# A change to a kernel

A Trainium2 kernel in raw Bass. Each change is traced through the code before it is run; then its result is given, and at the end why.

## The inputs

From the reference program:

~~~python
kernel_name = 'mk_hybrid_d2_jaxref_r8_8602c6'
~~~

The reference program's inputs, by name, type and shape:

~~~text
L0_attn_a_x: float32 [1, 2048, 128]
L0_attn_a_Wq: float32 [128, 512]
L0_attn_a_Wk: float32 [128, 512]
L0_attn_a_Wv: float32 [128, 128]
L0_attn_a_Wg: float32 [128, 128]
L0_attn_a_Wgk1: float32 [128, 16]
L0_attn_a_Wgk2: float32 [16, 512]
L0_attn_a_bgk2: float32 [512]
L0_attn_a_Wo: float32 [128, 128]
L0_attn_a_gnw: float32 [32]
L0_attn_b_Lambda: float32 [64]
L0_attn_b_log_dt: float32 [1]
L0_attn_b_B: float32 [64, 128]
L0_attn_b_C: float32 [128, 64]
L0_attn_b_D: float32 [128]
L0_ffn_w1_w: float32 [512, 128]
L0_ffn_w1_s: float32 [512]
L0_ffn_w2_w: float32 [512, 128]
L0_ffn_w2_s: float32 [512]
L0_ffn_h1_w: float32 [512, 512]
L0_ffn_h1_s: float32 [512]
L0_ffn_h2_w: float32 [512, 512]
L0_ffn_h2_s: float32 [512]
L0_ffn_w3_w: float32 [128, 512]
L0_ffn_w3_s: float32 [128]
L1_attn_a_W_dkv: float32 [128, 32]
L1_attn_a_W_uk: float32 [32, 512]
L1_attn_a_W_uv: float32 [32, 512]
L1_attn_a_W_dq: float32 [128, 64]
L1_attn_a_W_uq: float32 [64, 512]
L1_attn_a_W_qr: float32 [64, 256]
L1_attn_a_W_kr: float32 [128, 32]
L1_attn_a_W_out: float32 [512, 128]
L1_attn_a_idx_wq: float32 [128, 256]
L1_attn_a_idx_wk: float32 [128, 64]
L1_attn_a_idx_w: float32 [4]
L1_attn_a_raw_delta: float32 [16]
L1_attn_b_W_q: float32 [128, 128]
L1_attn_b_b_q: float32 [128]
L1_attn_b_W_k: float32 [128, 128]
L1_attn_b_b_k: float32 [128]
L1_attn_b_W_v: float32 [128, 128]
L1_attn_b_b_v: float32 [128]
L1_attn_b_W_o: float32 [128, 128]
L1_attn_b_b_o: float32 [128]
L1_ffn_w_gate: int32 [384, 128]
L1_ffn_w_up: int32 [384, 128]
L1_ffn_w_down: int32 [128, 384]
~~~

## The kernel

This version passes the check below. Parts that the changes do not touch are left out, as marked.

~~~python
from contextlib import ExitStack
import numpy as np
import concourse.bass as bass
from concourse import mybir
F32 = mybir.dt.float32
I32 = mybir.dt.int32
U32 = mybir.dt.uint32
ALU = mybir.AluOpType
ACT = mybir.ActivationFunctionType
P = 128
T = 2048
C = 512
NCH = T // C
NT = T // P
EPS_LN = 1e-5
LN0 = 2
STORES_K, STORES_Q = 16, 96
EPS_LIN = 1e-6
GH, GDK, GDV, GCHUNK = 4, 128, 32, 64
NH, DR, DC, DCQ, DH = 8, 32, 32, 64, 64
NIH = 4
KTOP, LW = 96, 64
JG = KTOP - LW
# ... lines 24 to 27 left out
WIN = LW + GQ
# ... lines 29 to 36 left out
NM2 = HID2 // P
LH, LDK = 16, 8
def shape_tables():
    f32 = np.float32
    t = {}
    t["ident"] = np.eye(P, dtype=f32)
    t["center"] = (np.eye(P) - 1.0 / P).astype(f32)
    t["mean_all"] = np.full((P, P), 1.0 / P, f32)
    same = np.arange(P)[:, None] // GDV == np.arange(P)[None, :] // GDV
    t["mean_head"] = (same / GDV).astype(f32)
# ... lines 47 to 53 stand in the diff
    t["cols"] = cols
    half = DR // 2
    theta = 1.0 / 10000.0 ** (2.0 * np.arange(half) / DR)
    pos = np.arange(T)
    q_g = theta[:, None] * pos[None, :]
    q_l = theta[:, None] * (pos + np.maximum(pos - (LW - 1), 0))[None, :]
    for name, a in (("qg", q_g), ("ql", q_l)):
        t["cos_" + name] = np.tile(np.cos(a), (NH, 1)).astype(f32)
        t["sin_" + name] = np.tile(np.sin(a), (NH, 1)).astype(f32)
    c, s = np.cos(q_g), np.sin(q_g)
    t["key_rope"] = np.concatenate([c, c, -s, s]).astype(f32)
    a = (LW + np.arange(JG))[:, None] * theta[None, :]
    row = np.concatenate([np.cos(a), np.cos(a), -np.sin(a), np.sin(a), np.ones((JG, DC))], axis=1)
    t["rank_rope"] = np.tile(row, (P // JG, 1)).astype(f32)
    r = np.arange(P)
    tq, q = r % QD, r // (NH * QD) * QD + r % QD
    own = (np.arange(P) // JG)[None, :] == tq[:, None]
    x = np.arange(WIN)[None, :]
    near = (x >= 1 + q[:, None]) & (x <= LW + q[:, None])
    first = np.broadcast_to(x < LW, (P, WIN))
    t["score_mask"] = np.where(np.concatenate([own, near], 1), 0, NEG).astype(f32)
    t["score_mask_first"] = np.where(np.concatenate([own, first], 1), 0, NEG).astype(f32)
    p, s = np.arange(P)[:, None], np.arange(KTOP)[None, :]
    past, local = s <= p - LW, (s <= p) & (s > p - LW)
    local = local | ((p < LW) & (s < LW))
    t["index_mask_first"] = np.where(local, LOWEST, np.where(past, 0, NEG)).astype(f32)
    t["index_mask"] = np.where(np.arange(P)[None, :] <= p, 0, LOWEST).astype(f32)
# ... lines 81 to 88 left out
class Steps:
    def __init__(self, eng, sem):
        self.eng, self.sem, self.base, self.loop, self.k = eng, sem, 0, 0, 0
    def enter(self, i, per):
        self.loop, self.k = i * per, 0
    def leave(self, per, times):
        assert self.k == per, (self.k, per)
        self.base, self.loop, self.k = self.base + per * times, 0, 0
    def did(self, ins):
        self.k += 1
        ins.then_inc(self.sem, 1)
        self.eng.wait_ge(self.sem, self.base + self.loop + self.k)
def hybrid_kernel(nc, d, out):
    with ExitStack() as ctx:
        def sem(name):
            return ctx.enter_context(nc.semaphore(name))
# ... lines 105 to 109 left out
        bank = [bank2[i // 2][:, (i % 2) * C:(i % 2) * C + C] for i in range(8)]
        x = sb("x", [P, T])
        xn = sb("xn", [P, T])
# ... lines 113 to 116 left out
        ident, center, mean_all, mean_head = load("ident"), load("center"), load("mean_all"), load("mean_head")
        same_head, gla_mask, scan_keep, cols = load("same_head"), load("gla_mask"), load("scan_keep"), load("cols")
# ... lines 119 to 121 left out
        eps_col, one_col = cols[:, 0:1], cols[:, 1:2]
        gWv, gWg, gWo, Wgk1, Wgk2 = (load(n) for n in ("gWv", "gWg", "gWo", "Wgk1", "Wgk2"))
        bgk2, gnw = load("bgk2"), load("gnw")
# ... lines 125 to 132 left out
        arena = sb("arena", [P, ARENA])
        at = [0]
        def part(*shape, parts=P):
            n = int(np.prod(shape))
            assert at[0] + n <= ARENA, (at[0], n)
            v = arena[0:parts, at[0]:at[0] + n]
            at[0] += n
            if len(shape) == 2:
                v = v.rearrange("p (a b) -> p a b", a=shape[0])
            return v
# ... lines 143 to 155 stand in the diff
        a_exp, a_dt, a_neg, a_dec, carry = (part(1, parts=64) for _ in range(5))
        keep, states = part(C, parts=64), part(T, parts=64)
        at[0] = LAYER
        KL, ki = part(T, parts=ROW), part(T)
        qi = part(2, T)
        Muv = part(NH, P, parts=DC)
        TOPK = at[0]
        WuqT, WukT = part(NH, DCQ, parts=DH), part(NH, DC, parts=DH)
        WuvT, Wout = part(NH, DC, parts=DH), part(NH, P, parts=DH)
        Mq = part(NH * DC, parts=DCQ)
        key_rope = part(C, parts=2 * DR)
        rope_tab = part(4, C)
        cq, raw, rows = part(C, parts=DCQ), part(C, parts=ROW), part(4, ROW)
        k_abs = part(C, parts=2 * DR)
        q_abs, mu = part(2, C), part(2, C)
        rot = part(4, C)
        rot_t = part(2, C)
        qt_sb = part(2, C)
        at[0] = TOPK
        I_s = part(2, T)
        relu = part(4, C)
        top8 = part(JG)
        idx_f = part(JG)
        G = [part(P // 4, ROW) for _ in range(2)]
        QL_in, QG_in = part(NH, P, parts=ROW), part(NH, P, parts=ROW)
        QL, QG = part(NG, P, parts=ROW), part(NG, P, parts=ROW)
        Vloc = [part(NG, DC, parts=WIN) for _ in range(2)]
# ... lines 183 to 190 left out
        at[0] = LAYER
# ... lines 192 to 196 left out
        lq = part(C)
        den, rden, lo = part(C), part(C), part(C)
        at[0] = LAYER
        ia = part(NM2, C)
        gate_i, up_i, down_i = (sb(n, [P, HID2], I32) for n in ("gate_i", "up_i", "down_i"))
        idx_u = sb("idx_u", [P, JG], U32)
        idx_T = sb("idx_T", [P, NT, P // 4], U32)
        key_table = dram("key_table", (T, ROW))
        q_rot = {n: dram("q_" + n, (2, P, T)) for n in ("l", "g")}
        q_lat = dram("q_lat", (NH * DC, T))
        (s_tab, s_gla, s_ssm, s_ffn, s_tk, s_lin, s_int) = (
            sem("loaded_" + n) for n in ("tables", "gla", "ssm", "ffn", "topk", "lin", "int"))
        x_loaded, x_ready = sem("x_loaded"), sem("x_ready")
        ln_centered, ln_squared, ln_var, ln_sd, ln_applied = (
            sem("ln_" + n) for n in ("centered", "squared", "var", "sd", "applied"))
        dve_step, act_step, pool_step, pe_step = sem("dve_step"), sem("act_step"), sem("pool_step"), sem("pe_step")
        LOADS = {
            s_tab: ["ident", "center", "mean_all", "cols"],
            s_gla: ["gWv", "gWg", "gWo", "Wgk1", "Wgk2", "bgk2", "gnw", "mean_head", "gla_mask", "scan_keep"],
            s_ffn: ["w1", "w2", "h1", "h2", "w3", "w1s", "w2s", "h1s", "h2s", "w3s"],
            s_ssm: ["lam", "log_dt", "sBT", "sCT", "sD"],
            s_tk: ["Wkeys", "Wdq", "Wqr1", "Wqr2", "Wiq", "Wik", "iw", "rank_rope", "score_mask",
                   "score_mask_first", "index_mask", "index_mask_first"],
            s_lin: ["lWqT", "lWkvT", "lWoT", "lbq", "lbkv", "lbo", "same_head", "decay_col", "ones_row"],
# ... lines 221 to 234 stand in the diff
        (t_w, t_wm, t_wc, t_wdone, t_cq, t_cqs, t_raw, t_kln, t_rawd, t_kl, t_rows, t_rowss, t_iq, t_iqs, t_qp,
         t_qln, t_rot, t_qlat, t_qlats, t_tab) = (
            sem("topk_" + n) for n in (
                "weights", "merged", "merged_copied", "setup_done", "cq", "cq_copied", "raw_keys", "key_log",
                "keys_ready", "local_keys", "key_rows", "key_rows_copied", "index_proj", "index_copied",
                "query_proj", "query_log", "rotated", "q_latent", "q_latent_copied", "rope_tables"))
        t_store_k, t_store_q = sem("topk_keys_stored"), sem("topk_queries_stored")
        (i_s, i_relu, i_used, i_done, i_perm, i_idx) = (
            sem("index_" + n) for n in ("scores", "relu", "relu_used", "picked", "permuted", "ready"))
        gathered = [[sem(f"gathered{b}_{g}") for g in range(NG)] for b in range(2)]
        q_loaded, a_q = sem("queries_loaded"), sem("queries_regrouped")
        v_loaded = [sem(f"local_values_loaded{b}") for b in range(2)]
        (a_rot, a_gt, a_gts, a_s, a_max, a_exp_s, a_pt, a_pts, a_pv, a_pn, a_otc, a_y, a_x) = (
            sem("attn_" + n) for n in (
                "rows_rotated", "rows_turned", "rows_turned_copied", "scores", "max", "probs", "probs_turned",
                "probs_copied", "values", "probs_normed", "out_copied", "projected",
                "added"))
        (l_q, l_qr, l_qf, l_xs, l_kv, l_kvs, l_KV, l_KVa, l_W, l_nd, l_o, l_y, l_in) = (
            sem("lin_" + n) for n in (
                "q", "q_relu", "q_features", "chunk_staged", "kv", "kv_features", "outer", "outer_added",
                "weights_ready", "num_den", "normed", "projected", "decay_loaded"))
        n_w, n_up, n_silu, n_gated, n_down = (
            sem("int_" + n) for n in ("weights_ready", "up", "silu", "gated", "down"))
        stored = sem("stored")
        ATTN_LAG = NG
        PICK_SLOTS = NG * NT - 6
# ... lines 261 to 268 left out
        SUMS = [[((i, "sum", u), w + 60) for u, (_, w, _) in enumerate(index_units(i))] for i in range(NT)] + [[]]
        PICKS = [[((i, "mask", 0), 190)] +
# ... lines 271 to 283 left out
        for i in range(NT):
            end = start + cost(SUMS[i + 1] + PICKS[i]) / per_slot
# ... lines 286 to 297 left out
        L_GLA, L_FFN0, L_SSM, L_FFN1, L_TOPK, L_INT0, L_LIN, L_INT1 = range(8)
        def chunk(a, c):
            return a[:, bass.ds(c * C, C)]
        block = ctx.enter_context(nc.Block())
        @block.sync
        def _(sp):
            sp.dma_start(x[:, :], d["xT"]).then_inc(x_loaded, 16)
            for s, names in LOADS.items():
                for n in names:
                    sp.dma_start(LOAD[n][:], d[n]).then_inc(s, 16)
                if s is s_gla:
                    sp.dma_start(gWq, d["gWq"]).then_inc(s, 16)
                    sp.dma_start(gWk, d["gWk"]).then_inc(s, 16)
            for n, dst in (("gate_i", gate_i), ("up_i", up_i), ("down_i", down_i)):
                sp.dma_start(dst[:], d[n]).then_inc(s_int, 16)
            sp.wait_ge(x_ready, 4 * L_TOPK + 4)
            for n, dst in (("WuqT", WuqT), ("WukT", WukT), ("WuvT", WuvT), ("Wout", Wout)):
                sp.dma_start(dst, d[n]).then_inc(t_w, 16)
            with sp.Fori(0, NCH) as c:
                sp.wait_ge(t_rot, c + 1)
                for k, n in enumerate(("cos_ql", "sin_ql", "cos_qg", "sin_qg")):
                    sp.dma_start(rope_tab[:, k, :], chunk(d[n], c)).then_inc(t_tab, 16)
                sp.dma_start(key_rope, chunk(d["key_rope"], c)).then_inc(t_tab, 16)
                sp.wait_ge(t_rowss, c + 1)
                sp.dma_start(key_table[bass.ds(c * C, C), :].rearrange("(b p) r -> p b r", p=P), rows)\
                    .then_inc(t_store_k, 16)
                sp.wait_ge(t_qlats, 2 * c + 2)
                for k in range(2):
                    sp.dma_start(chunk(q_lat[k * P:k * P + P, :], c), qt_sb[:, k, :]).then_inc(t_store_q, 16)
                sp.wait_ge(t_rot, c + 2)
                for k, n in enumerate("llgg"):
                    sp.dma_start(chunk(q_rot[n][k % 2], c), rot[:, k, :]).then_inc(t_store_q, 16)
            sp.wait_ge(t_store_q, STORES_Q * (NCH + 1))
            sp.wait_ge(t_store_k, STORES_K * (NCH + 1))
            sp.wait_ge(t_rot, NCH + 1)
            for i in range(NT):
# ... lines 334 to 336 left out
                half = DR // 2
                for dst, n in ((QL_in, "l"), (QG_in, "g")):
                    for r in range(4):
                        src = q_rot[n][r % 2][:, i * P:(i + 1) * P].rearrange("(h f) t -> f h t", f=half)
                        sp.dma_start(dst[r * half:(r + 1) * half], src).then_inc(q_loaded, 16)
# ... lines 342 to 348 left out
            sp.wait_ge(x_ready, 4 * L_LIN + 4)
            sp.dma_start(decay_row, d["decay_row"]).then_inc(l_in, 16)
            with sp.Fori(0, NCH) as c:
                sp.wait_ge(x_ready, 4 * L_INT1 + 5 + c)
                sp.dma_start(chunk(out, c), chunk(x, c)).then_inc(stored, 16)
            sp.wait_ge(stored, 16 * NCH)
        @block.gpsimd
        def _(pool):
            pool.wait_ge(t_store_k, STORES_K * (NCH + 1))
            pool.wait_ge(t_rot, NCH + 1)
            for i in range(NT):
# ... lines 360 to 363 left out
                for q in range(P // 4):
                    pool.indirect_dma_start(
                        out=G[b][:, q, :], out_offset=None, in_=key_table,
                        in_offset=bass.IndirectOffsetOnAxis(ap=idx_T[:, i, q:q + 1], axis=0),
                    ).then_inc(gathered[b][q // 4], 16)
        @block.tensor
        def _(pe):
            def mm(out_, lhsT, rhs, start=True, stop=True, **kw):
                return pe.matmul(out_, lhsT, rhs, start=start, stop=stop, **kw)
            def layer_norm(k):
                with pe.Fori(0, 2) as r:
                    for u in range(2):
                        n = 4 * k + r * 2 + u
                        pe.wait_ge(x_ready, n + 1)
                        pe.wait_ge(ln_applied, LN0 + n - 1)
                        mm(bank[4 + u], center[:], chunk(x, r * 2 + u)).then_inc(ln_centered, 1)
                    for u in range(2):
                        pe.wait_ge(ln_squared, 4 * k + r * 2 + u + 1)
# ... lines 382 to 433 stand in the diff
                    n = 4 * k + c
                    pe.wait_ge(ln_applied, LN0 + 4 * layer + 1 + c)
                    pe.wait_ge(x_ready, 4 * layer + 4 + c)
                    for m in range(NM):
                        if m >= 2:
                            pe.wait_ge(f_gated, 4 * n + m - 1)
                        mm(bank[2 * (m % 2)], w1[:, m * P:m * P + P], chunk(xn, c))
                        mm(bank[2 * (m % 2) + 1], w2[:, m * P:m * P + P], chunk(xn, c)).then_inc(f_up, 1)
                    pe.wait_ge(f_gated, 4 * n + NM)
# ... lines 443 to 455 left out
            def ssm():
                pe.wait_ge(s_ssm, N_SSM)
                with pe.Fori(0, NCH) as c:
                    pe.wait_ge(ln_applied, LN0 + 4 * L_SSM + 1 + c)
                    pe.wait_ge(x_ready, 4 * L_SSM + 4 + c)
                    mm(bank[0][0:64, :], sBT[:], chunk(xn, c)).then_inc(ss_u, 1)
                    pe.wait_ge(ss_x, c + 1)
                    mm(bank[1], sCT[:], chunk(states, c)).then_inc(ss_y, 1)
            def topk_setup():
                pe.wait_ge(s_tk, N_TK)
                pe.wait_ge(t_w, 64)
                pe.wait_ge(x_ready, 4 * L_TOPK + 4)
# ... lines 468 to 473 left out
                pe.wait_ge(ln_applied, LN0 + 4 * L_TOPK + 4)
                with pe.Fori(0, NCH) as c:
                    pe.wait_ge(t_rot, c + 1)
                    mm(bank[0][0:DCQ, :], Wdq[:], chunk(xn, c)).then_inc(t_cq, 1)
                    mm(bank[1][0:ROW, :], Wkeys[:], chunk(xn, c)).then_inc(t_raw, 1)
                    mm(bank[2], Wiq[:, 0:P], chunk(xn, c))
                    mm(bank[3], Wiq[:, P:2 * P], chunk(xn, c))
                    mm(bank[4], Wik[:], chunk(xn, c)).then_inc(t_iq, 1)
# ... lines 482 to 496 left out
            def index_scores(i, k):
# ... lines 498 to 501 left out
                lo_ = 64 * (h % 2)
                mm(bank[6 + u % 2][:, 0:w], qi[lo_:lo_ + 64, h // 2, i * P:(i + 1) * P],
                   ki[lo_:lo_ + 64, s0:s0 + w]).then_inc(i_s, 1)
            def index_turn(i):
                pe.wait_ge(i_done, i + 1)
                bank5_free((i_idx, i + 1))
                for tq in range(4):
                    last = mm(bank[5][JG * tq:JG * tq + JG, 256:256 + P // 4], idx_f, ident[:, tq:P:4],
                              tile_position=(0, JG * tq), skip_group_check=True)
# ... lines 511 to 518 left out
            def scores(n):
# ... lines 520 to 554 left out
            def topk():
                pe.wait_ge(t_rot, NCH + 1)
# ... lines 557 to 574 left out
                pe.wait_ge(a_x, NT)
            def int_ffn(layer, k):
                pe.wait_ge(n_w, 3)
                with pe.Fori(0, NCH) as c:
                    n = 4 * k + c
                    pe.wait_ge(ln_applied, LN0 + 4 * layer + 1 + c)
                    pe.wait_ge(x_ready, 4 * layer + 4 + c)
                    for m in range(NM2):
# ... lines 583 to 585 left out
                        mm(bank[2 * (m % 2) + 1], up_w[:, m * P:m * P + P], chunk(xn, c)).then_inc(n_up, 1)
# ... lines 587 to 590 left out
            def linear_attention():
                pe.wait_ge(s_lin, N_LIN)
                pe.wait_ge(ln_applied, LN0 + 4 * L_LIN + 4)
                with pe.Fori(0, NCH) as c:
                    pe.wait_ge(l_KVa, c + 1)
                    mm(bank[0], lWqT[:], chunk(xn, c)).then_inc(l_q, 1)
# ... lines 597 to 607 left out
                with pe.Fori(0, NCH) as c:
                    pe.wait_ge(x_ready, 4 * L_LIN + 4 + c)
                    mm(bank[0], KVm, chunk(qf, c))
                    mm(bank[1], Den, chunk(qf, c)).then_inc(l_nd, 1)
# ... lines 612 to 632 left out
        def _(act):
            steps = Steps(act, act_step)
            fn = nc.scalar.activation
            def layer_norm(k):
                with act.Fori(0, 2) as r:
                    for u in range(2):
                        act.wait_ge(ln_centered, 4 * k + r * 2 + u + 1)
                        fn(sq[:, u, :], bank[4 + u], ACT.Square).then_inc(ln_squared, 1)
                    for u in range(2):
                        act.wait_ge(ln_var, 4 * k + r * 2 + u + 1)
                        fn(sd[:, u, :], bank[6 + u], ACT.Sqrt, bias=eps_col).then_inc(ln_sd, 1)
            def softplus_neg_abs(dst, done, parts=P):
# ... lines 645 to 670 stand in the diff
                with act.Fori(0, NCH) as c:
                    n = 4 * k + c
                    for m in range(NM):
                        act.wait_ge(f_up, 4 * n + m + 1)
                        fn(fb[:, m, :], bank[2 * (m % 2)], ACT.Silu, scale=w1s[:, m:m + 1]).then_inc(f_silu, 1)
                    for m in range(NM):
                        act.wait_ge(f_h1, 4 * n + m + 1)
                        fn(fb[:, m, :], bank[m], ACT.Gelu, scale=h1s[:, m:m + 1]).then_inc(f_g1, 1)
                    for m in range(NM):
                        act.wait_ge(f_h2, 4 * n + m + 1)
                        fn(fa[:, m, :], bank[m], ACT.Gelu, scale=h2s[:, m:m + 1]).then_inc(f_g2, 1)
            def ssm():
                act.wait_ge(s_ssm, N_SSM)
                act.wait_ge(x_ready, 4 * L_SSM + 4)
                fn(a_exp, lam[:], ACT.Exp)
                fn(a_dt, log_dt[:], ACT.Exp).then_inc(ss_a, 1)
                act.wait_ge(ss_a, 2)
                fn(a_dec, a_neg, ACT.Exp, scale=-1.0).then_inc(ss_a, 1)
            def topk_setup():
                act.wait_ge(t_wm, 1)
                fn(Mq, bank[0][0:DCQ, 0:NH * DC], ACT.Copy).then_inc(t_wc, 1)
                for a in range(2):
                    fn(Muv[:, 4 * a:4 * a + 4, :], bank[1 + a][0:DC, :].rearrange("c (h d) -> c h d", h=4),
                       ACT.Copy).then_inc(t_wc, 1)
                with act.Fori(0, NCH) as c:
                    steps.enter(c, 4)
                    act.wait_ge(t_cq, c + 1)
                    fn(cq, bank[0][0:DCQ, :], ACT.Copy).then_inc(t_cqs, 1)
# ... lines 699 to 704 left out
                    fn(chunk(ki, c), bank[4], ACT.Copy).then_inc(t_iqs, 1)
# ... lines 706 to 709 left out
                    act.wait_ge(t_store_q, STORES_Q * (c + 1))
                    act.wait_ge(t_qlat, 2 * c + 1)
                    fn(qt_sb[:, 0, :], bank[7], ACT.Copy).then_inc(t_qlats, 1)
                    act.wait_ge(t_qlat, 2 * c + 2)
                    fn(qt_sb[:, 1, :], bank[0], ACT.Copy).then_inc(t_qlats, 1)
                    act.wait_ge(t_store_k, STORES_K * (c + 1))
# ... lines 716 to 719 left out
            def index_relu(i, k):
# ... lines 721 to 725 left out
                fn(relu[:, u % 4, 0:w], bank[6 + u % 2][:, 0:w], ACT.Relu).then_inc(i_relu, 1)
# ... lines 727 to 736 left out
            def rows_copy(n):
# ... lines 738 to 740 left out
                fn(GT[n % 2], bank[2 + n % 2][0:ROW, :], ACT.Copy).then_inc(a_gts, 1)
# ... lines 742 to 747 left out
            def probs_copy(n):
# ... lines 749 to 752 left out
                fn(PTg[n % 2], score_bank(n)[:, 0:P], ACT.Copy).then_inc(a_pts, 1)
# ... lines 754 to 761 left out
            def topk():
                act.wait_ge(t_rot, NCH + 1)
                act.wait_ge(t_store_q, STORES_Q * (NCH + 1))
                act.wait_ge(t_store_k, STORES_K * (NCH + 1))
# ... lines 766 to 780 left out
            def int_ffn(layer, k):
                act.wait_ge(x_ready, 4 * layer + 4)
                with act.Fori(0, NCH) as c:
                    n = 4 * k + c
                    for m in range(NM2):
                        act.wait_ge(n_up, NM2 * n + m + 1)
                        fn(ia[:, m, :], bank[2 * (m % 2)], ACT.Silu).then_inc(n_silu, 1)
            def linear_attention():
                act.wait_ge(x_ready, 4 * L_LIN + 4)
                with act.Fori(0, NCH) as c:
                    act.wait_ge(l_q, c + 1)
                    fn(lq, bank[0], ACT.Relu, bias=lbq[:]).then_inc(l_qr, 1)
# ... lines 793 to 811 left out
        def _(dve):
            v = nc.vector
            steps = Steps(dve, dve_step)
            def layer_norm(k):
                with dve.Fori(0, 2) as r:
                    steps.enter(r, 2)
                    for u in range(2):
                        dve.wait_ge(ln_sd, 4 * k + r * 2 + u + 1)
                        steps.did(v.reciprocal(sd[:, u, :], sd[:, u, :]))
                        v.tensor_tensor(chunk(xn, r * 2 + u), bank[4 + u], sd[:, u, :], ALU.mult)\
                            .then_inc(ln_applied, 1)
                steps.leave(2, 2)
            def heads(a, n=GH):
# ... lines 825 to 877 stand in the diff
                    n = 4 * k + c
                    for m in range(NM):
                        dve.wait_ge(f_silu, 4 * n + m + 1)
                        v.scalar_tensor_tensor(fa[:, m, :], bank[2 * (m % 2) + 1], w2s[:, m:m + 1], fb[:, m, :],
                                               ALU.mult, ALU.mult).then_inc(f_gated, 1)
                    dve.wait_ge(f_down, n + 1)
                    v.scalar_tensor_tensor(chunk(x, c), bank[0], w3s[:], chunk(x, c), ALU.mult, ALU.add)\
                        .then_inc(x_ready, 1)
            def ssm():
                dve.wait_ge(s_ssm, N_SSM)
                dve.wait_ge(ss_a, 1)
                v.tensor_tensor(a_neg, a_exp, a_dt, ALU.mult).then_inc(ss_a, 1)
                steps.did(v.memset(keep, 1.0))
                dve.wait_ge(ss_a, 3)
                steps.did(v.tensor_scalar(keep, keep, a_dec, None, ALU.mult))
                steps.did(v.memset(carry, 0.0))
                steps.leave(3, 1)
                with dve.Fori(0, NCH) as c:
                    steps.enter(c, 2)
                    dve.wait_ge(ss_u, c + 1)
                    v.tensor_tensor_scan(chunk(states, c), keep, bank[0][0:64, :], carry, ALU.mult, ALU.add)\
                        .then_inc(ss_x, 1)
                    dve.wait_ge(ss_x, c + 1)
                    steps.did(v.tensor_copy(carry, states[:, bass.ds(c * C + C - 1, 1)]))
                    dve.wait_ge(ln_applied, LN0 + 4 * L_SSM + 4)
                    steps.did(v.scalar_tensor_tensor(chunk(x, c), chunk(xn, c), sD[:], chunk(x, c),
                                                     ALU.mult, ALU.add))
                    dve.wait_ge(ss_y, c + 1)
                    v.tensor_tensor(chunk(x, c), chunk(x, c), bank[1], ALU.add).then_inc(x_ready, 1)
                steps.leave(2, NCH)
            def topk_setup():
                with dve.Fori(0, NCH) as c:
# ... lines 910 to 920 left out
                    dve.wait_ge(t_store_q, STORES_Q * (c + 1))
                    for k in range(2):
                        cos, sin = rope_tab[:, 2 * k, :], rope_tab[:, 2 * k + 1, :]
                        for b, (f0, f1, op) in enumerate(((cos, sin, ALU.subtract), (sin, cos, ALU.add))):
# ... lines 925 to 931 left out
                            if k == 1 and b == 1:
                                last.then_inc(t_rot, 1)
                                dve.wait_ge(t_rot, c + 2)
# ... lines 935 to 937 left out
            def pick(i, what, k):
# ... lines 939 to 941 left out
                if what == "sum":
# ... lines 943 to 948 left out
                    else:
                        dve.wait_ge(i_used, u)
                        ins = v.scalar_tensor_tensor(s_, r_, iw[:, h:h + 1], s_, ALU.mult, ALU.add)
# ... lines 952 to 972 left out
            def rows_rotate(n):
# ... lines 974 to 977 left out
                v.tensor_tensor(GR[n % 2], G[i % 2][:, 4 * g:4 * g + 4, :],
                                rank_rope[:].unsqueeze(1).to_broadcast([P, 4, ROW]), ALU.mult).then_inc(a_rot, 1)
            def row_max(n):
# ... lines 981 to 989 left out
                v.tensor_scalar(nb[:, b:b + 1], mx[:, b:b + 1], -SCALE, None, ALU.mult).then_inc(a_max, 1)
            def probs_norm(n):
# ... lines 992 to 994 left out
                v.tensor_scalar(Pr[b], Pr[b], rsum[:, b:b + 1], None, ALU.mult).then_inc(a_pn, 1)
            def add_tile(i):
                dve.wait_ge(a_y, i + 1)
                xt = x[:, i * P:(i + 1) * P]
                v.tensor_tensor(xt, xt, bank[5][:, 128:256], ALU.add).then_inc(a_x, 1)
                if i % 4 == 3:
                    dve.wait_ge(a_x, i + 1)
                    v.engine_nop().then_inc(x_ready, 1)
            def topk():
                dve.wait_ge(s_tk, N_TK)
                dve.wait_ge(t_store_q, STORES_Q * (NCH + 1))
                dve.wait_ge(t_store_k, STORES_K * (NCH + 1))
# ... lines 1007 to 1027 left out
            def int_ffn(layer, k):
                with dve.Fori(0, NCH) as c:
# ... lines 1030 to 1035 left out
                    v.tensor_tensor(chunk(x, c), chunk(x, c), bank[0], ALU.add).then_inc(x_ready, 1)
            def linear_attention():
                dve.wait_ge(s_lin, N_LIN)
                dve.wait_ge(ln_applied, LN0 + 4 * L_LIN + 4)
                steps.did(v.memset(KV, 0.0))
                steps.did(v.memset(lv4, 1.0))
                steps.leave(2, 1)
                dve.wait_ge(l_in, 16)
                with dve.Fori(0, NCH) as c:
                    v.tensor_copy(xs_c, chunk(xn, c)).then_inc(l_xs, 1)
                    dve.wait_ge(l_qr, c + 1)
                    v.tensor_tensor(chunk(qf, c), lq, chunk(decay_row, c), ALU.mult)
                    for j in range(4):
                        dve.wait_ge(l_kv, 4 * c + j + 1)
                        kv = bank[1 + j % 2]
                        v.tensor_scalar(lk4[:, j, :], kv[:, 0:P], 0.0, decay_col[:, bass.ds(4 * c + j, 1)],
                                        ALU.max, ALU.mult)
                        v.tensor_copy(lv4[:, j, 0:P], kv[:, P:2 * P]).then_inc(l_kvs, 1)
                    dve.wait_ge(l_KV, c + 1)
                    v.tensor_tensor(KV, KV, bank[3][:, 0:P + 1], ALU.add).then_inc(l_KVa, 1)
                    dve.wait_ge(l_KVa, c + 2)
                v.tensor_tensor(KVm, KV[:, 0:P], same_head[:], ALU.mult).then_inc(l_W, 1)
                v.tensor_scalar(Den, same_head[:], KV[:, P:P + 1], None, ALU.mult).then_inc(l_W, 1)
                with dve.Fori(0, NCH) as c:
                    steps.enter(c, 2)
                    dve.wait_ge(l_nd, c + 1)
                    steps.did(v.tensor_scalar(den, bank[1], EPS_LIN, None, ALU.add))
                    steps.did(v.reciprocal(rden, den))
                    v.tensor_tensor(lo, bank[0], rden, ALU.mult).then_inc(l_o, 1)
                    dve.wait_ge(l_y, c + 1)
                    v.scalar_tensor_tensor(chunk(x, c), bank[2], lbo[:], chunk(x, c), ALU.add, ALU.add)\
# ... lines 1067 to 1073 stand in the diff
            v.engine_nop().then_inc(x_ready, 4)
            int_weights()
            layer_norm(L_GLA)
            gla()
            layer_norm(L_FFN0)
            ffn(L_FFN0, 0)
            layer_norm(L_SSM)
            ssm()
            layer_norm(L_FFN1)
            ffn(L_FFN1, 1)
# ... lines 1084 to 1092 left out
def lay_out(i):
    A, B, F, K, L, N = "L0_attn_a_", "L0_attn_b_", "L0_ffn_", "L1_attn_a_", "L1_attn_b_", "L1_ffn_"
    def fold(w):
        return w.reshape(-1, P, w.shape[1]).transpose(1, 0, 2)
    def col(w):
        return w.reshape(-1, P).T
    d = {"xT": i[A + "x"][0].T}
# ... lines 1100 to 1102 left out
    d["gnw"] = np.tile(i[A + "gnw"], GH)[:, None]
# ... lines 1104 to 1111 left out
    half = DR // 2
# ... lines 1113 to 1142 left out
~~~

## The check

Each version is built for the chip and then run in the instruction-level simulator with its race detector on. The run must end, and the outputs must be finite and agree with the reference within bounds. A version can fail by a data race, a semaphore race, a deadlock, NaN or inf, wrong values, a read of memory that it has not written, or a refusal by the build. The simulator fills memory that was never written with NaN and refuses most reads of bytes that still belong to an earlier tile.

## Change 1, to the kernel above

~~~diff
--- before.py
+++ after.py
@@ -47,7 +47,7 @@
     t["same_head"] = (np.arange(P)[:, None] // LDK == np.arange(P)[None, :] // LDK).astype(f32)
     j, i = np.arange(P)[:, None], np.arange(P)[None, :]
     t["gla_mask"] = ((j <= i) & (j // GCHUNK == i // GCHUNK)).astype(f32)
-    t["scan_keep"] = np.tile((np.arange(P) % GCHUNK != 0).astype(f32), (P, GH))
+    t["scan_keep"] = np.tile((np.arange(C) % GCHUNK != 0).astype(f32), (P, 1))
     cols = np.zeros((P, 4), f32)
     cols[:, 0] = EPS_LN
     cols[:, 1] = 1.0
@@ -143,13 +143,16 @@
         sq, sd = part(2, C), part(2, C)
         LAYER = at[0]
         gWq, gWk = part(GH * GDK), part(GH * GDK)
-        xs_t, r_sb = part(P), part(P, parts=16)
-        zb, ab, lg, Gc = (part(GH, P) for _ in range(4))
-        eG, emG, qg, kI, kIT, AT = (part(GH, P) for _ in range(6))
-        vt, S, S_in = part(P), part(P), part(P)
-        eg, egr = part(P), part(P)
+        xs_t, r_sb = part(P), part(C, parts=16)
+        neg_bgk2 = part(GH)
+        G_all, relu_z = part(GH, T), part(GH, T)
+        eG = [part(GH, P) for _ in range(2)]
+        qg = [part(GH, P) for _ in range(2)]
+        emG, kI, kIT, AT = (part(GH, P) for _ in range(4))
+        vt = [part(P) for _ in range(2)]
+        S, S_in = [part(P) for _ in range(2)], part(P)
         oT, gate = part(T), part(T)
-        o_sq, o_sd = part(C), part(C)
+        o_sq, o_sd = part(2, C), part(2, C)
         at[0] = LAYER
         fa, fb = part(NM, C), part(NM, C)
         at[0] = LAYER
@@ -221,14 +224,14 @@
         }
         assert {n for v in LOADS.values() for n in v} == set(LOAD)
         N_TAB, N_GLA, N_FFN, N_SSM, N_TK, N_LIN = (16 * len(v) for v in LOADS.values())
-        (g_xs, g_r, g_rs, g_zqk, g_vg, g_lnz, g_G, g_exp, g_eg, g_qk, g_kT, g_kTs, g_A, g_AT, g_vts, g_o, g_dS,
-         g_S, g_out, g_osq, g_oms, g_osd, g_on, g_y) = (
+        (g_nb, g_r, g_rs, g_z, g_rect, g_ln, g_G, g_xs, g_v, g_vts, g_proj, g_exp, g_qk, g_A, g_AT, g_kT, g_kTs,
+         g_dS, g_S, g_Su, g_o, g_out, g_gp, g_gate, g_osq, g_oms, g_osd, g_on, g_y) = (
             sem("gla_" + n) for n in (
-                "tile_staged", "lowrank", "lowrank_copied", "projected", "vg_projected", "log_gate", "cumulated",
-                "decays", "gate_exp", "scaled", "k_turned", "k_turned_copied", "scores", "scores_masked",
-                "v_copied", "read_out", "state_add", "state_ready", "tile_done", "squared", "mean_sq", "rms",
+                "neg_bias", "lowrank", "lowrank_copied", "gate_logits", "logits_read", "gate_log", "cumulated",
+                "tile_staged", "v_projected", "v_copied", "qk_projected", "decays", "qk_scaled", "scores",
+                "scores_masked", "k_turned", "k_turned_copied", "state_add", "state_ready", "first_state_used",
+                "read_out", "read_out_copied", "gate_projected", "gate_ready", "squared", "mean_sq", "rms",
                 "normed", "projected_out"))
-        g_zb = sem("gla_gate_biased")
         f_up, f_silu, f_gated, f_h1, f_g1, f_h2, f_g2, f_down = (
             sem("ffn_" + n) for n in ("up", "silu", "gated", "hidden1", "gelu1", "hidden2", "gelu2", "down"))
         ss_a, ss_u, ss_x, ss_y = (sem("ssm_" + n) for n in ("decay_ready", "inputs", "states", "outputs"))
@@ -382,52 +385,78 @@
                         mm(bank[6 + u], mean_all[:], sq[:, u, :]).then_inc(ln_var, 1)
             def gla():
                 pe.wait_ge(s_gla, N_GLA + 32)
-                pe.wait_ge(ln_applied, LN0 + 4 * L_GLA + 4)
-                with pe.Fori(0, NT) as i:
-                    pe.wait_ge(g_xs, i + 1)
-                    pe.wait_ge(g_out, i + 1)
-                    mm(bank[0][0:16, 0:P], Wgk1[:], xs_t).then_inc(g_r, 1)
+                with pe.Fori(0, NCH) as c:
+                    pe.wait_ge(ln_applied, LN0 + 4 * L_GLA + 1 + c)
+                    pe.wait_ge(g_rect, GH * c + 1)
+                    mm(bank[0][0:16, :], Wgk1[:], chunk(xn, c)).then_inc(g_r, 1)
+                    pe.wait_ge(g_rs, c + 1)
                     for h in range(GH):
-                        mm(bank[2][:, h * P:h * P + P], gWq[:, h * GDK:(h + 1) * GDK], xs_t)
-                        mm(bank[3][:, h * P:h * P + P], gWk[:, h * GDK:(h + 1) * GDK], xs_t)
-                    mm(bank[7][:, 256:384], gWg[:], xs_t)
-                    mm(bank[7][:, 384:512], xs_t, gWv[:]).then_inc(g_vg, 1)
-                    pe.wait_ge(g_rs, i + 1)
+                        pe.wait_ge(g_rect, GH * c + h + 1)
+                        mm(bank[h], Wgk2[:, h * GDK:(h + 1) * GDK], r_sb).then_inc(g_z, 1)
+                pe.wait_ge(g_rect, GH * NCH + GH)
+                def project(n, first=False):
+                    pe.wait_ge(g_xs, n + 1)
+                    if not first:
+                        pe.wait_ge(g_vts, n)
+                        pe.wait_ge(g_qk, n)
+                    mm(bank[2][:, 0:P], xs_t, gWv[:]).then_inc(g_v, 1)
                     for h in range(GH):
-                        last = mm(bank[1][:, h * P:h * P + P], Wgk2[:, h * GDK:(h + 1) * GDK], r_sb)
-                    last.then_inc(g_zqk, 1)
+                        mm(bank[0][:, h * P:h * P + P], gWq[:, h * GDK:(h + 1) * GDK], xn[:, bass.ds(n * P, P)])
+                        last = mm(bank[1][:, h * P:h * P + P], gWk[:, h * GDK:(h + 1) * GDK],
+                                  xn[:, bass.ds(n * P, P)])
+                    last.then_inc(g_proj, 1)
+                def tile(i, u, first=False, last_tile=False):
                     pe.wait_ge(g_qk, i + 1)
                     for h in range(GH):
-                        last = mm(bank[5][:, h * P:h * P + P], kI[:, h, :], qg[:, h, :])
+                        last = mm(bank[5][:, h * P:h * P + P], kI[:, h, :], qg[u][:, h, :])
                     last.then_inc(g_A, 1)
                     for h in range(GH):
                         last = pe.transpose(bank[4][:, h * P:h * P + P], kI[:, h, :], ident[:])
                     last.then_inc(g_kT, 1)
+                    if not last_tile:
+                        project(i + 1)
+                    pe.wait_ge(g_kTs, i + 1)
+                    pe.wait_ge(g_vts, i + 1)
+                    pe.wait_ge(g_S, 2 * i + 1)
+                    for half in range(2):
+                        lo_, hi_ = half * GCHUNK, (half + 1) * GCHUNK
+                        for h in range(GH):
+                            last = mm(bank[6 + half][:, GDV * h:GDV * h + GDV],
+                                      kIT[lo_:hi_, h, :], vt[u][lo_:hi_, GDV * h:GDV * h + GDV])
+                    last.then_inc(g_dS, 1)
                     pe.wait_ge(g_AT, i + 1)
-                    pe.wait_ge(g_vts, i + 1)
+                    if not first:
+                        pe.wait_ge(g_out, i)
                     for h in range(GH):
-                        mm(bank[6][GDV * h:GDV * h + GDV, 0:P], vt[:, GDV * h:GDV * h + GDV], AT[:, h, :],
+                        mm(bank[3][GDV * h:GDV * h + GDV, 0:P], vt[u][:, GDV * h:GDV * h + GDV], AT[:, h, :],
                            stop=False, tile_position=(0, GDV * h), skip_group_check=True)
                     for half in range(2):
                         lo_, hi_ = half * GCHUNK, (half + 1) * GCHUNK
-                        pe.wait_ge(g_S, i * 2 + half + 1)
+                        if half == 1:
+                            pe.wait_ge(g_S, 2 * i + 2)
                         for h in range(GH):
-                            last = mm(bank[6][GDV * h:GDV * h + GDV, lo_:hi_], S[:, GDV * h:GDV * h + GDV],
-                                      qg[:, h, lo_:hi_], start=False, stop=True, tile_position=(0, GDV * h),
+                            last = mm(bank[3][GDV * h:GDV * h + GDV, lo_:hi_], S[half][:, GDV * h:GDV * h + GDV],
+                                      qg[u][:, h, lo_:hi_], start=False, stop=True, tile_position=(0, GDV * h),
                                       skip_group_check=True)
-                        if half == 1:
-                            last.then_inc(g_o, 1)
-                        if half == 0:
-                            pe.wait_ge(g_kTs, i + 1)
-                        for h in range(GH):
-                            last = mm(bank[7][:, half * P + GDV * h:half * P + GDV * h + GDV],
-                                      kIT[lo_:hi_, h, :], vt[lo_:hi_, GDV * h:GDV * h + GDV])
-                        last.then_inc(g_dS, 1)
-                with pe.Fori(0, NCH) as c:
-                    pe.wait_ge(g_osq, c + 1)
-                    mm(bank[0], mean_head[:], o_sq).then_inc(g_oms, 1)
-                    pe.wait_ge(g_on, c + 1)
-                    mm(bank[1], gWo[:], chunk(oT, c)).then_inc(g_y, 1)
+                        last.then_inc(g_Su if half == 0 else g_o, 1)
+                project(0, first=True)
+                tile(0, 0, first=True)
+                with pe.Fori(0, NT // 2 - 1) as r:
+                    for u in (1, 0):
+                        tile(2 * r + 2 - u, u)
+                tile(NT - 1, 1, last_tile=True)
+                with pe.Fori(0, 2) as r:
+                    for u in range(2):
+                        c = 2 * r + u
+                        pe.wait_ge(g_gate, c + 1)
+                        mm(bank[u], gWg[:], chunk(xn, c)).then_inc(g_gp, 1)
+                with pe.Fori(0, 2) as r:
+                    for u in range(2):
+                        pe.wait_ge(g_osq, 2 * r + u + 1)
+                        mm(bank[2 + u], mean_head[:], o_sq[:, u, :]).then_inc(g_oms, 1)
+                    for u in range(2):
+                        pe.wait_ge(g_on, 2 * r + u + 1)
+                        mm(bank[u], gWo[:], chunk(oT, 2 * r + u)).then_inc(g_y, 1)
             def ffn(layer, k):
                 pe.wait_ge(s_ffn, N_FFN)
                 with pe.Fori(0, NCH) as c:
@@ -645,26 +674,58 @@
                 steps.did(fn(dst, dst, ACT.Exp, scale=-1.0))
                 fn(dst, dst, ACT.Ln, bias=one_col[0:parts]).then_inc(done, 1)
             def gla():
-                with act.Fori(0, NT) as i:
-                    steps.enter(i, 2)
-                    act.wait_ge(g_r, i + 1)
-                    fn(r_sb, bank[0][0:16, 0:P], ACT.Copy).then_inc(g_rs, 1)
-                    act.wait_ge(g_zb, i + 1)
-                    steps.did(fn(ab, zb, ACT.Abs))
-                    softplus_neg_abs(ab, g_lnz)
-                    act.wait_ge(g_vts, i + 1)
-                    fn(eg, bank[7][:, 256:384], ACT.Exp, scale=-1.0).then_inc(g_eg, 1)
-                    act.wait_ge(g_G, i + 1)
-                    fn(eG, Gc, ACT.Exp, scale=1.0 / 16)
-                    fn(emG, Gc, ACT.Exp, scale=-1.0 / 16).then_inc(g_exp, 1)
+                act.wait_ge(g_nb, 1)
+                for c in range(NCH):
+                    act.wait_ge(g_r, c + 1)
+                    fn(r_sb, bank[0][0:16, :], ACT.Copy).then_inc(g_rs, 1)
+                    for h in range(GH):
+                        act.wait_ge(g_z, GH * c + h + 1)
+                        fn(chunk(G_all[:, h, :], c), bank[h], ACT.Abs, bias=bgk2[:, h:h + 1])
+                        fn(chunk(relu_z[:, h, :], c), bank[h], ACT.Relu, scale=-1.0, bias=neg_bgk2[:, h:h + 1])\
+                            .then_inc(g_rect, 1)
+                    act.wait_ge(g_rect, GH * (c + 2))
+                    g = G_all[:, :, bass.ds(c * C, C)]
+                    steps.did(fn(g, g, ACT.Exp, scale=-1.0))
+                steps.leave(NCH, 1)
+                for c in range(NCH):
+                    g = G_all[:, :, bass.ds(c * C, C)]
+                    fn(g, g, ACT.Ln, bias=one_col).then_inc(g_ln, 1)
+                def prepare(n, u, first=False):
+                    if not first:
+                        act.wait_ge(g_S, 2 * n - 1)
+                        act.wait_ge(g_qk, n)
+                    act.wait_ge(g_G, NT)
+                    fn(eG[u], G_all[:, :, bass.ds(n * P, P)], ACT.Exp, scale=-1.0 / 16)
+                    fn(emG, G_all[:, :, bass.ds(n * P, P)], ACT.Exp, scale=1.0 / 16).then_inc(g_exp, 1)
+                def values_copy(n, u):
+                    act.wait_ge(g_v, n + 1)
+                    fn(vt[u], bank[2][:, 0:P], ACT.Copy).then_inc(g_vts, 1)
+                def tile(i, u, first=False, last_tile=False):
+                    if not last_tile:
+                        prepare(i + 1, 1 - u)
                     act.wait_ge(g_kT, i + 1)
+                    if not first:
+                        act.wait_ge(g_dS, i)
                     fn(kIT, bank[4].rearrange("p (h d) -> p h d", h=GH), ACT.Copy).then_inc(g_kTs, 1)
-                steps.leave(2, NT)
-                act.wait_ge(g_out, NT + 1)
-                with act.Fori(0, NCH) as c:
-                    fn(o_sq, chunk(oT, c), ACT.Square).then_inc(g_osq, 1)
-                    act.wait_ge(g_oms, c + 1)
-                    fn(o_sd, bank[0], ACT.Sqrt, bias=eps_col).then_inc(g_osd, 1)
+                    if not last_tile:
+                        values_copy(i + 1, 1 - u)
+                prepare(0, 0, first=True)
+                values_copy(0, 0)
+                tile(0, 0, first=True)
+                with act.Fori(0, NT // 2 - 1) as r:
+                    for u in (1, 0):
+                        tile(2 * r + 2 - u, u)
+                tile(NT - 1, 1, last_tile=True)
+                for c in range(NCH):
+                    act.wait_ge(g_gp, c + 1)
+                    fn(chunk(gate, c), bank[c % 2], ACT.Silu).then_inc(g_gate, 1)
+                act.wait_ge(g_out, NT)
+                with act.Fori(0, 2) as r:
+                    for u in range(2):
+                        fn(o_sq[:, u, :], chunk(oT, 2 * r + u), ACT.Square).then_inc(g_osq, 1)
+                    for u in range(2):
+                        act.wait_ge(g_oms, 2 * r + u + 1)
+                        fn(o_sd[:, u, :], bank[2 + u], ACT.Sqrt, bias=eps_col).then_inc(g_osd, 1)
             def ffn(layer, k):
                 act.wait_ge(s_ffn, N_FFN)
                 act.wait_ge(x_ready, 4 * layer + 4)
@@ -825,53 +886,79 @@
                 return a.rearrange("p (h t) -> p h t", h=n)
             def gla():
                 dve.wait_ge(s_gla, N_GLA + 32)
-                v.memset(S, 0.0).then_inc(g_S, 1)
-                with dve.Fori(0, NT) as i:
-                    steps.enter(i, 5)
-                    dve.wait_ge(ln_applied, LN0 + 4 * L_GLA + 4)
-                    dve.wait_ge(g_vg, i + 1)
-                    v.tensor_copy(xs_t, xn[:, bass.ds(i * P, P)]).then_inc(g_xs, 1)
-                    dve.wait_ge(g_zqk, i + 1)
-                    v.tensor_tensor(zb, heads(bank[1]), bgk2[:].unsqueeze(2).to_broadcast([P, GH, P]), ALU.add)\
-                        .then_inc(g_zb, 1)
-                    dve.wait_ge(g_vg, i + 2)
-                    v.tensor_copy(vt, bank[7][:, 384:512]).then_inc(g_vts, 1)
-                    dve.wait_ge(g_lnz, i + 1)
-                    dve.wait_ge(g_zb, i + 1)
-                    steps.did(v.scalar_tensor_tensor(zb, zb, 0.0, ab, ALU.min, ALU.subtract))
-                    v.tensor_tensor_scan(Gc.rearrange("p h t -> p (h t)"), scan_keep[:],
-                                         zb.rearrange("p h t -> p (h t)"), 0.0, ALU.mult, ALU.add)\
-                        .then_inc(g_G, 1)
-                    dve.wait_ge(g_exp, i + 1)
-                    v.scalar_tensor_tensor(qg, heads(bank[2]), GDK ** -0.5, eG, ALU.mult, ALU.mult)
-                    v.tensor_tensor(kI, heads(bank[3]), emG, ALU.mult).then_inc(g_qk, 1)
-                    dve.wait_ge(g_eg, i + 1)
-                    steps.did(v.tensor_scalar(egr, eg, 1.0, None, ALU.add))
-                    steps.did(v.reciprocal(egr, egr))
-                    v.tensor_tensor(gate[:, bass.ds(i * P, P)], bank[7][:, 256:384], egr, ALU.mult)
+                v.tensor_scalar(neg_bgk2, bgk2[:], -1.0, None, ALU.mult).then_inc(g_nb, 1)
+                v.memset(S[0], 0.0).then_inc(g_S, 1)
+                with dve.Fori(0, NCH) as c:
+                    steps.enter(c, 1)
+                    dve.wait_ge(g_ln, c + 1)
+                    g, z = (a[:, :, bass.ds(c * C, C)] for a in (G_all, relu_z))
+                    steps.did(v.tensor_tensor(z, z, g, ALU.add))
+                    for h in range(GH):
+                        last = v.tensor_tensor_scan(chunk(G_all[:, h, :], c), scan_keep[:], chunk(relu_z[:, h, :], c),
+                                                    0.0, ALU.mult, ALU.add)
+                    last.then_inc(g_G, C // P)
+                steps.leave(1, NCH)
+                def scale_qk(n, u):
+                    dve.wait_ge(g_exp, n + 1)
+                    dve.wait_ge(g_proj, n + 1)
+                    v.scalar_tensor_tensor(qg[u], heads(bank[0]), GDK ** -0.5, eG[u], ALU.mult, ALU.mult)
+                    v.tensor_tensor(kI, heads(bank[1]), emG, ALU.mult).then_inc(g_qk, 1)
+                def stage(n):
+                    v.tensor_copy(xs_t, xn[:, bass.ds(n * P, P)]).then_inc(g_xs, 1)
+                def read_out(n):
+                    dve.wait_ge(g_o, n + 1)
+                    v.tensor_copy(oT[:, bass.ds(n * P, P)], bank[3][:, 0:P]).then_inc(g_out, 1)
+                def tile(i, u, first=False, last_tile=False):
+                    if not last_tile:
+                        dve.wait_ge(g_v, i + 1)
+                        stage(i + 1)
                     dve.wait_ge(g_A, i + 1)
+                    if not first:
+                        dve.wait_ge(g_o, i)
                     v.tensor_tensor(AT, heads(bank[5]), gla_mask[:].unsqueeze(1).to_broadcast([P, GH, P]),
                                     ALU.mult).then_inc(g_AT, 1)
+                    if not first:
+                        read_out(i - 1)
+                    if not last_tile:
+                        scale_qk(i + 1, 1 - u)
+                    dve.wait_ge(g_dS, i + 1)
                     for half in range(2):
-                        dve.wait_ge(g_dS, 2 * i + half + 1)
                         dve.wait_ge(g_S, 2 * i + half + 1)
-                        steps.did(v.tensor_tensor(S_in, S, bank[7][:, half * P:half * P + P], ALU.add))
+                        steps.did(v.tensor_tensor(S_in, S[half], bank[6 + half][:, 0:P], ALU.add))
+                        if half == 1:
+                            dve.wait_ge(g_Su, i + 1)
                         end = (half + 1) * GCHUNK - 1
-                        v.tensor_tensor(heads(S), heads(S_in), eG[:, :, end:end + 1].to_broadcast([P, GH, GDV]),
-                                        ALU.mult).then_inc(g_S, 1)
-                    dve.wait_ge(g_o, i + 1)
-                    v.tensor_copy(oT[:, bass.ds(i * P, P)], bank[6][:, 0:P]).then_inc(g_out, 1)
-                steps.leave(5, NT)
-                with dve.Fori(0, NCH) as c:
-                    steps.enter(c, 2)
-                    dve.wait_ge(g_osd, c + 1)
-                    steps.did(v.reciprocal(o_sd, o_sd))
-                    steps.did(v.tensor_tensor(chunk(oT, c), chunk(oT, c), o_sd, ALU.mult))
-                    v.scalar_tensor_tensor(chunk(oT, c), chunk(oT, c), gnw[:], chunk(gate, c), ALU.mult, ALU.mult)\
-                        .then_inc(g_on, 1)
-                    dve.wait_ge(g_y, c + 1)
-                    v.tensor_tensor(chunk(x, c), chunk(x, c), bank[1], ALU.add).then_inc(x_ready, 1)
-                steps.leave(2, NCH)
+                        v.tensor_tensor(heads(S[1 - half]), heads(S_in),
+                                        eG[u][:, :, end:end + 1].to_broadcast([P, GH, GDV]), ALU.mult)\
+                            .then_inc(g_S, 1)
+                stage(0)
+                scale_qk(0, 0)
+                steps.enter(0, 2)
+                tile(0, 0, first=True)
+                steps.leave(2, 1)
+                with dve.Fori(0, NT // 2 - 1) as r:
+                    steps.enter(r, 4)
+                    for u in (1, 0):
+                        tile(2 * r + 2 - u, u)
+                steps.leave(4, NT // 2 - 1)
+                tile(NT - 1, 1, last_tile=True)
+                steps.leave(2, 1)
+                read_out(NT - 1)
+                with dve.Fori(0, 2) as r:
+                    steps.enter(r, 4)
+                    for u in range(2):
+                        c = 2 * r + u
+                        dve.wait_ge(g_osd, c + 1)
+                        steps.did(v.reciprocal(o_sd[:, u, :], o_sd[:, u, :]))
+                        steps.did(v.tensor_tensor(chunk(oT, c), chunk(oT, c), o_sd[:, u, :], ALU.mult))
+                        dve.wait_ge(g_gate, c + 3)
+                        v.scalar_tensor_tensor(chunk(oT, c), chunk(oT, c), gnw[:], chunk(gate, c), ALU.mult, ALU.mult)\
+                            .then_inc(g_on, 1)
+                    for u in range(2):
+                        c = 2 * r + u
+                        dve.wait_ge(g_y, c + 1)
+                        v.tensor_tensor(chunk(x, c), chunk(x, c), bank[u], ALU.add).then_inc(x_ready, 1)
+                steps.leave(4, 2)
             def ffn(layer, k):
                 dve.wait_ge(s_ffn, N_FFN)
                 with dve.Fori(0, NCH) as c:
@@ -1067,7 +1154,7 @@
                         .then_inc(x_ready, 1)
                 steps.leave(2, NCH)
             v.engine_nop().then_inc(ln_applied, LN0)
-            for s, free in ((g_out, 1), (g_vg, 1), (t_rot, 1), (t_store_k, STORES_K), (t_store_q, STORES_Q),
+            for s, free in ((g_rect, GH), (g_gate, 2), (t_rot, 1), (t_store_k, STORES_K), (t_store_q, STORES_Q),
                             (l_KVa, 1)):
                 v.engine_nop().then_inc(s, free)
             dve.wait_ge(x_loaded, 16)
~~~

### Trace

1. The hunks, in order.
- `scan_keep`: still 512 wide, built from `np.arange(C)`.
- Arena: `r_sb` widened; `neg_bgk2`, `G_all`, `relu_z` added; `eG`, `qg`, `vt`, `S` doubled; `o_sq`, `o_sd` doubled; `zb, ab, lg, Gc, eg, egr` gone.
- Semaphores: new `g_*` list; `g_zb` gone.
- PE `gla`: gate logits by chunk (banks 0-3), tiles (q 0, k 1, v 2, read-out 3, kT 4, scores 5, state 6/7), gate and output tail (banks 0-3).
- ACT `gla`: Abs/Relu/Exp/Ln by chunk, decays one tile ahead, Silu gate.
- DVE `gla`: add and scans by chunk, pipelined tiles, ping-pong `S`, unrolled tail.
- Initial credits: `g_rect` 4, `g_gate` 2 replace `g_out` 1, `g_vg` 1.

2. Names and table. Targets: 17 on the first line plus 12 on the second, 29. Strings: 7+7+6+7+2 = 29. The old table tiled 128 columns four times and the new one has 512 columns; both are zero at each multiple of 64. Equal.

3. Space. From `LAYER`, in fp32 per partition: 1024 + 128 + 512 + 4 + 16384 + 2048 + 2048 + 256 + 384 + 4096 + 2048 = 28932. The assertion is `at[0] + n <= ARENA`, and ARENA's value is in omitted lines. The printed top-k parts from `LAYER` reach 9216 and then about 16960 more, taking eight groups, before omitted parts. ARENA therefore holds at least about 26000 there, with more behind it. The total cannot be formed; this remains an open risk, not a finding.

4. Logit phase, PE against ACT. Credit makes `g_rect` 4. Chunk 0: `pe.wait_ge(g_rect, 1)`, bank 0 gets the low rank, ACT copies it, `g_rs` 1, then heads wait for 1, 2, 3, 4, all met. Chunk 1 bank 0 needs 5, which is ACT's Relu of chunk 0 head 0. Head h of chunk c needs 4c+h+1, exactly the Relu of the same bank one chunk earlier. Last: chunk 3 head 3 needs 16. Could ACT overwrite `r_sb` while chunk c's logits read it? Its copy waits for `g_r` c+2, on a matmul issued after those; matmuls complete in program order. Closed.
Could ACT's increments stand in for the credit? ACT cannot increment before PE passes its first wait, which only the single increment of 4 can satisfy.

5. ACT chunk maths. Abs(z+b) goes to `G_all`, Relu(-z-b) to `relu_z`. `act.wait_ge(g_rect, GH * (c + 2))` is 8, 12, 16, 20: all own writes have finished before Exp. Exp is waited through `steps.did`; four steps match `steps.leave(NCH, 1)`. `neg_bgk2` is written before `g_nb` 1, and DVE had waited for the `bgk2` load. The result relu(-z)+ln(1+e^-|z|) is minus log-sigmoid, and the later scales flip sign: `eG` -1/16, `emG` +1/16. Consistent.

6. DVE chunk. `dve.wait_ge(g_ln, c + 1)` is followed by an add and a step wait, then four scans read `relu_z` and overwrite `G_all`. The old `G_all` reader was the add, already waited. `g_G` rises 4 per chunk to 16, and `act.wait_ge(g_G, NT)` wants 16. Does `stage(0)` read `xn` unordered, since the old `ln_applied` wait left? `g_ln` 4 needs ACT's last logits, whose PE loop waited `ln_applied` 6. Closed by that chain.

7. First tile. DVE stages `xs_t` (`g_xs` 1). PE passes `g_rect` 20 = 4+16, so banks 0-3 are free, then writes v, q, k (`g_v` 1, `g_proj` 1). ACT `prepare(0)` gives `g_exp` 1. `scale_qk(0,0)` gives `g_qk` 1. In `tile(0)` DVE waits `g_v` 1 and stages tile 1. PE does scores, turn and `project(1)`, which needs `g_xs` 2, `g_vts` 1 and `g_qk` 1; ACT's `values_copy(0, 0)` supplied the second. ACT `prepare(1)` needs `g_S` 1 (memset) and `g_qk` 1. ACT copies `kIT`, PE passes `g_kTs` 1 and writes banks 6 and 7. DVE masks AT, scales tile 1 after `g_proj` 2, then waits `g_dS` 1. No cycle.

8. State updates, middle tile i=7, u=1. `g_S` starts at 15. PE waits 15 before banks 6/7, so DVE has finished both earlier reads. Half 0 makes S[1], giving 16. PE's half 1 waits 16. Does DVE overwrite S[0] under PE's half-0 read? `dve.wait_ge(g_Su, i + 1)` wants 8, incremented by that read. PE gets there needing `g_AT` 8 and `g_out` 7; both precede this point on DVE, through `read_out(i - 1)`. S[1]'s old reader is tile 6 half 1, covered by `dve.wait_ge(g_o, i)`. `S_in` reuse is covered by the `g_S` waits.

9. Other tile buffers.
- `eG[u]` for n: `g_S` 2n-1 is the count after tile n-2, the last reader.
- `emG`: `g_qk` n covers `scale_qk(n-1)`.
- `qg[1-u]`: tile i-1's reader is covered by `g_o` i.
- `kI`: is the transpose of tile i finished? `g_proj` i+2 comes from matmuls issued after it, completing in order.
- `kIT`: `g_dS` i, now one per tile.
- `vt[1-u]`: `g_v` i+2 follows all of tile i-1 on PE.
- `xs_t`: `g_v` i+1 precedes staging.
- Bank 2: `g_vts` n. Banks 0/1: `g_qk` n. Bank 3: `g_out` i. Banks 4/5: the previous tile's `g_kTs` and `g_AT` waits.

10. PE flags. In bank 3 each head occupies its own 32-partition quadrant; the first matmul starts over 128 columns, and the halves add with `start=False`. The Trainium skill's page "PSUM — Partial Sum Buffer" puts clearing at bank by quadrant, so heads do not disturb one another. The dS halves use rows 0-63 and 64-127, different row tiles, but banks 6 and 7. The collision that page warns of for different row tiles needs one bank.

11. Loop indices. r=0: tiles 1, 2; r=3: 7, 8; r=6: 13, 14; then 15 with u=1. Parity follows u. DVE steps: 2, then 4 times 7, then 2; every `leave` matches. Tile 15 skips project, prepare and staging on all three engines.

12. Tail. PE gates wait 1, 2, 3, 4 with credit 2: chunk 2 waits for Silu 0 on bank 0, chunk 3 for Silu 1. DVE waits `g_gate` c+3, the matching Silu. Could gWo of chunk 0 write bank 0 while Silu 2 reads it? PE also waits `g_osq` 1, incremented by Square, after all Silus on ACT. The page describes ScalarE's queue as strict FIFO and completion increments as engine-attached; a later instruction's increment carries the earlier read. Bank 3 is free because Square waits `g_out` 16.
Second trip: `g_osq` 3 follows `g_oms` 2, freeing `o_sq`. Banks 2/3 and `o_sd` are freed by PE's `g_on` 2, since DVE multiplies by `o_sd` before it. Banks 0/1 are freed because `g_on` 3 follows both x additions on DVE. Steps: 4 per trip over two trips.

13. Next layer. `x_ready` goes 4 to 8, chunk order kept. Banks 6/7 were last read by tile 15's updates, before `read_out(15)`, and PE inherits `g_out` 16 through `g_osq`. `xn` is rewritten only after the Silus that consumed the gate matmuls.

14. Weighing. No ordering, count or value fault survives. The riskiest new access is the write of S[0] under PE's half-0 read, closed by `dve.wait_ge(g_Su, i + 1)`. The remaining doubt is the unprinted ARENA against 28932 plus the base; it would be a build refusal. The forecast is a pass.

Verdict before the run: it passes the check (chance of passing: 82 in 100).

### Result

The version passed the check.

## Why change 1 passed

A near version failed with a data race:

~~~text
PsumBankConflict: PSUM bank conflict (core 0): PE WRITE(bank6_7) and the earlier PE WRITE(bank6_7) both use PSUM bank 7, partitions 0-31, and nothing orders them: the earlier instruction is PE instruction #58 and engine PE is only synchronized with PE instructions through #45. PSUM collision: two Tensor Engine matmuls from different row tiles (stationary operands at SBUF partitions 0 and 64, tiling mode 64x128) write the same PSUM bank quadrant (partitions 0-127 and 0-127) without ordering. The PE array runs different row tiles of one tiling mode concurrently; on trn2 this is NRT error 1004 (PSUM_COLLISION) at 4 or more fp32 columns per matmul and silently wrong sums at 1-2 columns.
[cut]
~~~

From that version to this one (the hunks that bear on the fault; 11 others are left out):

~~~diff
--- before.py
+++ after.py
@@ -422,5 +422,5 @@
                         lo_, hi_ = half * GCHUNK, (half + 1) * GCHUNK
                         for h in range(GH):
-                            last = mm(bank[7][:, half * P + GDV * h:half * P + GDV * h + GDV],
+                            last = mm(bank[6 + half][:, GDV * h:GDV * h + GDV],
                                       kIT[lo_:hi_, h, :], vt[u][lo_:hi_, GDV * h:GDV * h + GDV])
                     last.then_inc(g_dS, 1)
@@ -927,5 +925,5 @@
                     for half in range(2):
                         dve.wait_ge(g_S, 2 * i + half + 1)
-                        steps.did(v.tensor_tensor(S_in, S[half], bank[7][:, half * P:half * P + P], ALU.add))
+                        steps.did(v.tensor_tensor(S_in, S[half], bank[6 + half][:, 0:P], ALU.add))
                         if half == 1:
                             dve.wait_ge(g_Su, i + 1)
~~~

The easiest place to break is the pair of state matmul groups. Change 1 removes the wait that stood between them. PE now issues both halves back to back after one `pe.wait_ge(g_S, 2 * i + 1)`. Half 0 takes its stationary operand from `kIT` rows 0 to 63 and half 1 from rows 64 to 127, so they sit in different row tiles. The rule comes from the message and from the Trainium skill's PSUM page: different row tiles of one tiling mode may not write one PSUM bank quadrant without ordering, even though both writers are TensorE.

`mm(bank[6 + half][:, GDV * h:GDV * h + GDV],` keeps this right, with DVE reading `bank[6 + half][:, 0:P]`. The near version wrote both halves to `bank[7]`, in separate column ranges. Its message names bank 7, stationary operands at partitions 0 and 64 and mode 64x128. These two groups fit that, while PE was synchronized only through #45 and the earlier write was #58.

The kernel before the change also put both halves in `bank[7]`. There `pe.wait_ge(g_S, i * 2 + half + 1)` stood before each half. For half 1 it needed a DVE update that had itself waited on half 0's `g_dS`. Across tiles, the new `g_S` wait still orders reuse of each bank.

The trace in hindsight. The forecast was right. Step 10 decided it: it noted that the halves use different row tiles, "but banks 6 and 7", and that the collision needs one bank. Step 8 supplies the order across tiles (15 before tile 7's writes). Step 14 ranked the `S[0]` overwrite as riskiest. That is a real hazard, closed by `dve.wait_ge(g_Su, i + 1)`, but the near run failed on the bank pair instead. Step 3 rested on an unprinted ARENA; its sum of 28932 stands, and the pass shows that the layout fits. The chip itself was not run.

To carry over. When a change removes a wait between matmuls of one tiling mode whose stationary operands start at different row partitions (here 0 and 64), check that they write different PSUM banks or quadrants or are still ordered; disjoint columns of one bank quadrant are not enough.
